# A change to a kernel

A Trainium2 kernel in Tile for eight cores. Each change is traced through the code before it is run; then its result is given, and at the end why.

## The inputs

From the reference program:

~~~python
kernel_name = 'mk_seq_preln_d1_jaxref_r8_c82277'
_drawn_inputs = setup_float32
def setup_float32(seed: int=0):
    np.random.seed(seed)
    _w = jnp.asarray
    def _L0_attn_setup():
        import jax, jax.numpy as jnp
        import numpy as np
        D_ATT_IN = 128
        NUM_HEADS = 16
        D_Q = 64
        D_V = 64
        D_MODEL = 128
        def _trunc_normal(key, shape, std):
            return jax.random.truncated_normal(key, -3.0, 3.0, shape, dtype=jnp.float32) * std
        key = jax.random.key(0)
        k_x, k_q, k_k, k_v, k_o = jax.random.split(key, 5)
        def init_w(k, out_f, in_f):
            s = np.sqrt(2.0 / (in_f + out_f))
            return _trunc_normal(k, (out_f, in_f), s)
        return {'in_features': jax.random.normal(k_x, (4, 256, D_ATT_IN), dtype=jnp.float32), 'w_q': init_w(k_q, NUM_HEADS * D_Q, D_ATT_IN), 'w_k': init_w(k_k, NUM_HEADS * D_Q, D_ATT_IN), 'w_v': init_w(k_v, NUM_HEADS * D_V, D_ATT_IN), 'w_o': init_w(k_o, D_MODEL, NUM_HEADS * D_V)}
    _L0_attn_in = _L0_attn_setup()
    def _L0_ffn_setup():
        import jax, jax.numpy as jnp
        import numpy as np
        E, K, D, H = (8, 2, 128, 256)
        B, S = (1, 128)
        def _grouped_swiglu(x_sorted, counts, w1, w2, w3):
            if hasattr(jax.lax, 'ragged_dot'):
                gs = counts.astype(jnp.int32)
                h = jax.nn.silu(jax.lax.ragged_dot(x_sorted, w1, gs)) * jax.lax.ragged_dot(x_sorted, w3, gs)
                return jax.lax.ragged_dot(h, w2, gs)
            pos = jnp.arange(x_sorted.shape[0])
            eid = jnp.searchsorted(jnp.cumsum(counts), pos, side='right')
            out = jnp.zeros((x_sorted.shape[0], w2.shape[-1]), x_sorted.dtype)
            for e in range(w1.shape[0]):
                xm = jnp.where((eid == e)[:, None], x_sorted, 0.0)
                he = jax.nn.silu(xm @ w1[e]) * (xm @ w3[e])
                out = out + he @ w2[e]
            return out
        key = jax.random.key(0)
        k0, k1, k2, k3, k4 = jax.random.split(key, 5)
        sD = 1.0 / np.sqrt(D)
        sH = 1.0 / np.sqrt(H)
        return {'hidden_states': jax.random.normal(k0, (B, S, D), jnp.float32), 'gate_w': jax.random.normal(k1, (E, D), jnp.float32) * sD, 'w1': jax.random.normal(k2, (E, D, H), jnp.float32) * sD, 'w2': jax.random.normal(k3, (E, H, D), jnp.float32) * sH, 'w3': jax.random.normal(k4, (E, D, H), jnp.float32) * sD}
    _L0_ffn_in = _L0_ffn_setup()
    _d = {'L0_attn_in_features': _L0_attn_in['in_features'], 'L0_attn_w_q': _L0_attn_in['w_q'], 'L0_attn_w_k': _L0_attn_in['w_k'], 'L0_attn_w_v': _L0_attn_in['w_v'], 'L0_attn_w_o': _L0_attn_in['w_o'], 'L0_ffn_gate_w': _L0_ffn_in['gate_w'], 'L0_ffn_w1': _L0_ffn_in['w1'], 'L0_ffn_w2': _L0_ffn_in['w2'], 'L0_ffn_w3': _L0_ffn_in['w3']}
    _x0 = _d['L0_attn_in_features']
    _d['L0_attn_in_features'] = jax.random.normal(jax.random.fold_in(jax.random.key(0), 1), (4, 1024, 128), dtype=_x0.dtype)
    del _x0
    return _d
def setup_float32(seed=0):
    import zlib
    import numpy as np
    out = dict(_drawn_inputs(seed))
    spreads = {}
    factors = {}
    for name, (base, spread) in spreads.items():
        noise = np.random.default_rng([zlib.crc32(name.encode()), seed]).standard_normal(out[name].shape)
        drawn = base * np.exp(spread * noise) if base else spread * noise
        out[name] = jnp.asarray(drawn.astype(out[name].dtype))
    for name, factor in factors.items():
        out[name] = (out[name] * factor).astype(out[name].dtype)
    return out
def setup_inputs():
    return {k: jnp.asarray(v).astype(jnp.bfloat16) for k, v in setup_float32(0).items()}
~~~

## The kernel

This version passes the check below.

~~~python
from contextlib import ExitStack
import concourse.bass as bass
from concourse import mybir
F32 = mybir.dt.float32
BF16 = mybir.dt.bfloat16
AF = mybir.ActivationFunctionType
OP = mybir.AluOpType
AX = mybir.AxisListType
ET = mybir.EngineType
NEG = -1e30
def input_shard_spec():
    return {"L0_attn_in_features": (("core_a", "core_b"), None, None)}
def kernel(tc, ins, outs):
    nc = tc.nc
    x = ins["L0_attn_in_features"]
    wq, wk, wv, wo = (ins["L0_attn_w_" + c] for c in "qkvo")
    gw, w1, w2, w3 = (ins["L0_ffn_" + c] for c in ("gate_w", "w1", "w2", "w3"))
    out = outs[0]
    act = nc.scalar.activation
    mm = nc.tensor.matmul
    vec, pool = nc.vector, nc.gpsimd
    with ExitStack() as es:
        cp = es.enter_context(tc.sbuf_pool(name="const", bufs=1))
        wp = es.enter_context(tc.sbuf_pool(name="work", bufs=10))
        psM = es.enter_context(tc.psum_pool(name="psM", bufs=1))
        psO = es.enter_context(tc.psum_pool(name="psO", bufs=2))
        psE = es.enter_context(tc.psum_pool(name="psE", bufs=3))
        psS = es.enter_context(tc.psum_pool(name="psS", bufs=2))
        xall = cp.tile([128, 4, 2, 128], BF16, name="xall")
        xr = x[0].rearrange("(t p r) d -> p t r d", t=4, r=2)
        wqs = cp.tile([128, 8, 128], BF16, name="wqs")
        wks = cp.tile([128, 8, 128], BF16, name="wks")
        wvs = cp.tile([128, 8, 128], BF16, name="wvs")
        wos = cp.tile([128, 128, 8], BF16, name="wos")
        gws = cp.tile([128, 128], BF16, name="gws")
        w1s = cp.tile([128, 8, 128, 2], BF16, name="w1s")
        w3s = cp.tile([128, 8, 128, 2], BF16, name="w3s")
        w2s = cp.tile([128, 8, 2, 128], BF16, name="w2s")
        xq = cp.tile([128, 4, 128], BF16, name="xq")
        xn = cp.tile([128, 8, 128], BF16, name="xn")
        xnT = cp.tile([128, 8, 128], BF16, name="xnT")
        A = cp.tile([128, 128], BF16, name="A")
        B = cp.tile([128, 128], BF16, name="B")
        woT = cp.tile([128, 8, 128], BF16, name="woT")
        gwT = cp.tile([128, 8], BF16, name="gwT")
        QT = cp.tile([128, 4, 128], BF16, name="QT")
        V = cp.tile([128, 8, 132], BF16, name="V")
        eps = cp.tile([128, 1], F32, name="eps")
        mhalf = cp.tile([128, 2], F32, name="mhalf")
        zero = cp.tile([128, 512], BF16, name="zero")
        ident = cp.tile([128, 128], BF16, name="ident")
        maskS = cp.tile([128, 2, 128], BF16, name="maskS")
        maskT = cp.tile([128, 2, 128], BF16, name="maskT")
        x1 = cp.tile([128, 4, 128], F32, name="x1")
        xn2 = cp.tile([128, 4, 128], BF16, name="xn2")
        xn2T = cp.tile([128, 4, 128], BF16, name="xn2T")
        wr = cp.tile([128, 4, 8], BF16, name="wr")
        rsm = cp.tile([128, 4], F32, name="rsm")
        every = cp.tile([128, 4, 8, 128], BF16, name="every")
        def bank(pl, tag, shape, dt=F32):
            return pl.tile(shape, dt, name=tag)
        def dummy(n, ap):
            for _ in range(n):
                mm(ap, zero[:, 0:128], zero[:], start=True, stop=True, skip_group_check=True)
        nc.scalar.preload_act_table_set("natural_log_exp_and_others")
        nc.sync.dma_start(out=xall[:, 0:2], in_=xr[:, 0:2])
        nc.scalar.dma_start(out=xall[:, 2:4], in_=xr[:, 2:4])
        nc.sync.dma_start(out=wks[:], in_=wk.rearrange("(p c) i -> p c i", c=8))
        nc.scalar.dma_start(out=wqs[:], in_=wq.rearrange("(p c) i -> p c i", c=8))
        nc.sync.dma_start(out=wos[:], in_=wo.rearrange("m (p c) -> m p c", c=8))
        nc.sync.dma_start(out=wvs[:], in_=wv.rearrange("(p c) i -> p c i", c=8))
        vec.memset(zero[:], 0.0)
        vec.memset(eps[:], 1e-5)
        vec.memset(V[:, :, 128:129], 1.0)
        vec.memset(gws[:], 0.0)
        nc.sync.dma_start(out=gws[0:8, :], in_=gw[:, :])
        nc.sync.dma_start(out=w1s[:], in_=w1.rearrange("e d (p c) -> d e p c", c=2))
        nc.sync.dma_start(out=w3s[:], in_=w3.rearrange("e d (p c) -> d e p c", c=2))
        nc.sync.dma_start(out=w2s[:], in_=w2.rearrange("e (p c) d -> p e c d", c=2))
        group = [list(range(8))]
        cc = es.enter_context(tc.collective(replica_groups=group, shared_outs=[every[:]], sems=4))
        xblk = [xall[:, j // 2, j % 2] for j in range(8)]
        with tc.manual_schedule(engines={ET.PE, ET.Activation, ET.DVE, ET.Pool}):
            h_ac = nc.scalar.snap(nc.scalar.partition_id() % 2, min_val=0, max_val=1)
            pool.memset(ident[:], 0.0)
            pool.affine_select(
                out=ident[:], in_=ident[:], compare_op=OP.not_equal, fill=1.0, base=0, pattern=[[-1, 128]], channel_multiplier=1
            )
            h_pl = pool.snap(pool.partition_id() % 2, min_val=0, max_val=1)
            mwS = cp.tile([128, 129], BF16, name="mwS")
            mwT = cp.tile([128, 129], BF16, name="mwT")
            pool.memset(mwS[:], 0.0)
            pool.affine_select(
                out=mwS[:], in_=mwS[:], compare_op=OP.is_ge, fill=NEG, base=0, pattern=[[-1, 129]], channel_multiplier=1
            )
            pool.memset(mwT[:], 0.0)
            pool.affine_select(
                out=mwT[:], in_=mwT[:], compare_op=OP.is_ge, fill=NEG, base=-1, pattern=[[1, 129]], channel_multiplier=-1
            )
            pool.tensor_copy(maskS[:, 0], mwS[:, 0:128])
            pool.tensor_copy(maskS[:, 1], mwS[:, bass.ds(1 - h_pl, 128)])
            pool.tensor_copy(maskT[:, 0], mwT[:, 1:129])
            pool.tensor_copy(maskT[:, 1], mwT[:, bass.ds(h_pl, 128)])
            pool.memset(mhalf[:], -0.5)
            st1 = cp.tile([128, 8, 6], F32, name="st1")
            mv1 = cp.tile([128, 8, 2], F32, name="mv1")
            ls1 = cp.tile([128, 8], F32, name="ls1")
            rs1 = cp.tile([128, 8], F32, name="rs1")
            def stats(js):
                for j in js:
                    vec.bn_stats(out=st1[:, j], in_=xblk[j])
            def aggr(js):
                for j in js:
                    vec.bn_aggr(out=mv1[:, j], in_=st1[:, j])
            def rstd(hf):
                c = slice(4 * hf, 4 * hf + 4)
                act(ls1[:, c], mv1[:, c, 1], AF.Ln, bias=eps[:])
                act(rs1[:, c], ls1[:, c], AF.Exp, scale=-0.5)
            nm1 = cp.tile([128, 8], F32, name="nm1")
            def shift(hf):
                c = slice(4 * hf, 4 * hf + 4)
                vec.scalar_tensor_tensor(nm1[:, c], mv1[:, c, 0], -1.0, rs1[:, c], OP.mult, OP.mult)
            def norm(e, js):
                for j in js:
                    e.tensor_scalar(xn[:, j], xblk[j], rs1[:, j : j + 1], nm1[:, j : j + 1], OP.mult, OP.add)
            a_ps = bank(psO, "o", [128, 128])
            wt0 = bank(psO, "o", [128, 512])
            dummy(9, wt0[:])
            stats(range(0, 4))
            aggr(range(0, 4))
            rstd(0)
            stats(range(4, 7))
            shift(0)
            norm(pool, (3,))
            norm(vec, (0, 1))
            act(xn[:, 2], xblk[2], AF.Identity, scale=rs1[:, 2:3], bias=nm1[:, 2:3])
            stats((7,))
            aggr(range(4, 8))
            for c in range(8):
                mm(a_ps[:], wqs[:, c], wks[:, c], start=c == 0, stop=c == 7)
            act(A[:], a_ps[:], AF.Copy, scale=1.0 / 32.0)
            t0 = bank(psM, "m", [128, 4, 128], BF16)
            for j in (0, 1, 2, 3):
                nc.tensor.transpose(t0[:, j], xn[:, j], ident[:])
            vec.tensor_copy(xnT[:, 0:4], t0[:])
            rstd(1)
            q0 = bank(psE, "e", [128, 2, 2, 128])
            mm(q0[:].rearrange("d t r q -> d (t r q)"), A[:], xnT[:, 0:4], start=True, stop=True)
            def q_copy(hf, q):
                nc.scalar.copy(
                    QT[:, 2 * hf : 2 * hf + 2], q[:, :, bass.ds(h_ac, 1), :].rearrange("d t a q -> d t (a q)")
                )
            q_copy(0, q0)
            shift(1)
            norm(pool, (7,))
            norm(vec, (4, 5, 6))
            pool.tensor_copy(xq[:], xall[:, :, bass.ds(h_pl, 1), :].rearrange("p t a d -> p t (a d)"))
            def scores(t, b):
                nk = 2 * t + 2
                n = min(4, nk - b)
                last = b + n == nk
                s = bank(psS, "s", [128, 4, 128])
                mm(s[:, 0:n], QT[:, t], xnT[:, b : b + n], start=True, stop=not last)
                if last:
                    mm(s[:, n - 2 : n], ident[:], maskS[:], start=False, stop=True)
                return s
            mx = cp.tile([128, 4, 2], F32, name="mx")
            ngm = cp.tile([128, 4], BF16, name="ngm")
            def rowmax(t, b, s):
                n = min(4, 2 * t + 2 - b)
                dst = mx[:, t, b // 4 : b // 4 + 1] if t >= 2 else ngm[:, t : t + 1]
                vec.tensor_reduce(dst, s[:, 0:n].rearrange("q j k -> q (j k)"), AX.X, OP.max, negate=True)
                if b == 4:
                    vec.tensor_tensor(ngm[:, t : t + 1], mx[:, t, 0:1], mx[:, t, 1:2], OP.min)
            def scores_t(t, b):
                nk = 2 * t + 2
                n = min(4, nk - b)
                st = bank(psE, "e", [128, 4, 128])
                for j in range(n):
                    mm(st[:, j], xnT[:, b + j], QT[:, t], start=j == 0, stop=False, skip_group_check=True)
                if b + n == nk:
                    mm(st[:, n - 2 : n], ident[:], maskT[:], start=False, stop=False, skip_group_check=True)
                return st
            def sub_max(t, b, st):
                n = min(4, 2 * t + 2 - b)
                mm(
                    st[:, 0:n],
                    ngm[:, t : t + 1].to_broadcast([128, 128]),
                    ident[:].unsqueeze(1).to_broadcast([128, n, 128]),
                    start=False,
                    stop=True,
                    skip_group_check=True,
                )
            pts = [cp.tile([128, 2 * t + 2, 128], BF16, name="pt%d" % t) for t in range(4)]
            def probs(t, b, st):
                n = min(4, 2 * t + 2 - b)
                act(pts[t][:, b : b + n], st[:, 0:n], AF.Exp)
            def attend(t):
                nk = 2 * t + 2
                o = bank(psO, "o", [128, 129])
                for j in range(nk):
                    mm(o[:], pts[t][:, j], V[:, j, 0:129], start=j == 0, stop=j == nk - 1)
                return o
            rds = [cp.tile([128, 1], F32, name="rd%d" % t) for t in range(4)]
            def denom(t, o):
                vec.reciprocal(rds[t][:], o[:, 128:129])
            def residual(t, o):
                vec.scalar_tensor_tensor(x1[:, t], o[:, 0:128], rds[t][:], xq[:, t], OP.mult, OP.add)
            def values(j0):
                v = bank(psM, "m", [128, 4, 128])
                for j in range(4):
                    mm(v[:, j], xnT[:, j0 + j], B[:], start=j == 0, stop=j == 3, skip_group_check=True)
                nc.scalar.copy(V[:, j0 : j0 + 4, 0:128], v[:])
            wa_ps = bank(psM, "m", [128, 4, 128], BF16)
            for c in range(4):
                nc.tensor.transpose(wa_ps[:, c], wos[:, :, c], ident[:])
            wb_ps = bank(psO, "o", [128, 4, 128], BF16)
            for c in range(4):
                nc.tensor.transpose(wb_ps[:, c], wos[:, :, 4 + c], ident[:])
            s0 = scores(0, 0)
            vec.tensor_copy(woT[:, 0:4], wa_ps[:])
            nc.scalar.copy(woT[:, 4:8], wb_ps[:])
            t1 = bank(psO, "o", [128, 4, 128], BF16)
            for j in range(4):
                nc.tensor.transpose(t1[:, j], xn[:, 4 + j], ident[:])
            s1 = scores(1, 0)
            rowmax(0, 0, s0)
            vec.tensor_copy(xnT[:, 4:8], t1[:])
            rowmax(1, 0, s1)
            b_ps = bank(psO, "o", [128, 128])
            for c in range(8):
                mm(b_ps[:], wvs[:, c], woT[:, c], start=c == 0, stop=c == 7)
            nc.scalar.copy(B[:], b_ps[:])
            q1 = bank(psE, "e", [128, 2, 2, 128])
            mm(q1[:].rearrange("d t r q -> d (t r q)"), A[:], xnT[:, 4:8], start=True, stop=True)
            q_copy(1, q1)
            st0 = scores_t(0, 0)
            sub_max(0, 0, st0)
            probs(0, 0, st0)
            values(0)
            g_ps = bank(psO, "o", [128, 128], BF16)
            nc.tensor.transpose(g_ps[:], gws[:], ident[:])
            vec.tensor_copy(gwT[:], g_ps[:, 0:8])
            s2a = scores(2, 0)
            rowmax(2, 0, s2a)
            s2b = scores(2, 4)
            rowmax(2, 4, s2b)
            st1_ = scores_t(1, 0)
            o0 = attend(0)
            sub_max(1, 0, st1_)
            probs(1, 0, st1_)
            s3a = scores(3, 0)
            denom(0, o0)
            residual(0, o0)
            s3b = scores(3, 4)
            rowmax(3, 0, s3a)
            st2a = scores_t(2, 0)
            o1 = attend(1)
            denom(1, o1)
            residual(1, o1)
            st2b = scores_t(2, 4)
            sub_max(2, 0, st2a)
            sub_max(2, 4, st2b)
            probs(2, 0, st2a)
            probs(2, 4, st2b)
            st2 = cp.tile([128, 4, 6], F32, name="st2")
            mv2 = cp.tile([128, 4, 2], F32, name="mv2")
            rs2 = cp.tile([128, 4], F32, name="rs2")
            def ln2_stats(hf):
                for t in (2 * hf, 2 * hf + 1):
                    vec.bn_stats(out=st2[:, t], in_=x1[:, t])
                for t in (2 * hf, 2 * hf + 1):
                    vec.bn_aggr(out=mv2[:, t], in_=st2[:, t])
                c = slice(2 * hf, 2 * hf + 2)
                if hf == 0:
                    act(rs2[:, c], mv2[:, c, 1], AF.Ln, bias=eps[:])
                    act(rs2[:, c], rs2[:, c], AF.Exp, scale=-0.5)
                else:
                    pool.tensor_scalar(rs2[:, c], mv2[:, c, 1], 1e-5, None, OP.add)
                    pool.tensor_tensor(rs2[:, c], rs2[:, c], mhalf[:], OP.pow)
            def ln2_apply(hf):
                for e, t in ((vec, 2 * hf), (vec, 2 * hf + 1)):
                    e.tensor_scalar(xn2[:, t], x1[:, t], mv2[:, t, 0:1], rs2[:, t : t + 1], OP.subtract, OP.mult)
            def ln2_turn(hf):
                tt = bank(psM, "m", [128, 2, 128], BF16)
                for u in range(2):
                    nc.tensor.transpose(tt[:, u], xn2[:, 2 * hf + u], ident[:])
                return tt
            def logits(hf):
                l = bank(psM, "m", [128, 2, 8])
                for u in range(2):
                    mm(l[:, u], xn2T[:, 2 * hf + u], gwT[:], start=u == 0, stop=u == 1, skip_group_check=True)
                return l
            def route_a(hf, l):
                k = str(hf)
                top = cp.tile([128, 2, 8], F32, name="top" + k)
                df = cp.tile([128, 2, 8], F32, name="df" + k)
                sl = cp.tile([128, 2, 8], F32, name="sl" + k)
                th = cp.tile([128, 2, 8], F32, name="th" + k)
                for u in range(2):
                    vec.max(out=top[:, u], in_=l[:, u])
                vec.tensor_tensor(df[:], l[:], top[:, :, 0:1].to_broadcast([128, 2, 8]), OP.subtract)
                vec.tensor_tensor(sl[:], l[:], top[:, :, 1:2].to_broadcast([128, 2, 8]), OP.is_ge)
                if hf == 0:
                    act(th[:], df[:], AF.Exp)
                else:
                    act(th[:], df[:], AF.Tanh, scale=0.5)
                return th, sl
            def route_b(hf, th, sl):
                k = str(hf)
                w = wr[:, 2 * hf : 2 * hf + 2]
                if hf == 0:
                    vec.tensor_tensor(w, th[:], sl[:], OP.mult)
                    return th
                ex = cp.tile([128, 2, 8], F32, name="ex" + k)
                dn = cp.tile([128, 2, 8], F32, name="dn" + k)
                vec.tensor_scalar(dn[:], th[:], -1.0, 1.0, OP.mult, OP.add)
                vec.reciprocal(dn[:], dn[:])
                vec.scalar_tensor_tensor(ex[:], th[:], 1.0, dn[:], OP.add, OP.mult)
                vec.tensor_tensor(w, ex[:], sl[:], OP.mult)
                return ex
            def route_sum(hf, ex):
                r = rsm[:, 2 * hf : 2 * hf + 2]
                vec.tensor_reduce(r, ex[:], AX.X, OP.add)
                vec.reciprocal(r, r)
            dg = [cp.tile([128, 8, 128], BF16, name="dg%d" % t) for t in range(4)]
            xw = [cp.tile([128, 8, 128], BF16, name="xw%d" % t) for t in range(4)]
            def diag(t, e0, e1, e):
                n = e1 - e0
                e.tensor_tensor(
                    dg[t][:, e0:e1],
                    ident[:].unsqueeze(1).to_broadcast([128, n, 128]),
                    wr[:, t, e0:e1].unsqueeze(2).to_broadcast([128, n, 128]),
                    OP.mult,
                )
            def weigh(t, e0, e1, copy, pre=0, where=(psE, "e")):
                ps = bank(*where, [128, 4, 128])
                dummy(pre, ps[:].rearrange("p e q -> p (e q)"))
                n = e1 - e0
                mm(ps[:, 0:n], xn2[:, t], dg[t][:, e0:e1], start=True, stop=True)
                copy(xw[t][:, e0:e1], ps[:, 0:n])
            ln2_stats(0)
            rowmax(3, 4, s3b)
            st3a = scores_t(3, 0)
            values(4)
            st3b = scores_t(3, 4)
            sub_max(3, 0, st3a)
            sub_max(3, 4, st3b)
            ln2_apply(0)
            probs(3, 0, st3a)
            probs(3, 4, st3b)
            tt = ln2_turn(0)
            vec.tensor_copy(xn2T[:, 0:2], tt[:])
            o2 = attend(2)
            l0 = logits(0)
            r0 = route_a(0, l0)
            o3 = attend(3)
            denom(2, o2)
            nc.scalar.preload_act_table_set("silu_and_others")
            w0 = route_b(0, *r0)
            denom(3, o3)
            def up(t, k, ws, rhs, pl, tag):
                h = bank(pl, tag, [128, 2, 2, 128])
                for e in range(2):
                    for c in range(2):
                        mm(
                            h[:, e, c],
                            ws[:, 2 * k + e, :, c],
                            rhs(2 * k + e),
                            start=e == 0 and c == 0,
                            stop=e == 1 and c == 1,
                            skip_group_check=True,
                        )
                return h
            def up1(t, k):
                h = up(t, k, w1s, lambda e: xn2T[:, t], psE, "e")
                s = wp.tile([128, 2, 2, 128], BF16, name="s")
                act(s[:], h[:], AF.Silu)
                return s
            def up3(t, k, s):
                h = up(t, k, w3s, lambda e: xw[t][:, e], psS, "s")
                g = wp.tile([128, 2, 2, 128], BF16, name="g")
                vec.tensor_tensor(g[:], h[:], s[:], OP.mult)
                return g
            def down(y, k, g):
                for e in range(2):
                    for c in range(2):
                        mm(
                            y[:],
                            g[:, e, c],
                            w2s[:, 2 * k + e, c],
                            start=k == 0 and e == 0 and c == 0,
                            stop=k == 3 and e == 1 and c == 1,
                        )
            outv = out.rearrange("b (t p hh) d -> t p b (hh d)", t=4, hh=2)
            def finish(t, y):
                mine = cp.tile([128, 128], BF16, name="mine%d" % t)
                vec.scalar_tensor_tensor(mine[:], y[:], rsm[:, t : t + 1], x1[:, t], OP.mult, OP.add)
                inc = cc.remote_dma_broadcast_einops(
                    every[:, t], mine[:], remote_sem=cc.sems[t], repeat="R p f -> S p R f"
                )
                cc.wait_inc(cc.sems[t], inc, acquire=[every[:, t]])
                nc.sync.dma_start(out=outv[t], in_=every[:, t].rearrange("p (b hh) d -> p b (hh d)", hh=2))
            state = {}
            def apply1():
                ln2_apply(1)
            def turn1():
                tt1 = ln2_turn(1)
                vec.tensor_copy(xn2T[:, 2:4], tt1[:])
            def route1a():
                state["r"] = route_a(1, logits(1))
            def route1b():
                state["w"] = route_b(1, *state["r"])
                diag(2, 0, 2, vec)
                diag(2, 2, 4, pool)
                diag(2, 4, 8, pool)
                diag(3, 0, 4, pool)
                diag(3, 4, 8, pool)
            def route1c():
                route_sum(1, state["w"])
                route_sum(0, w0)
            steps = [(t, k) for t in range(4) for k in range(4)]
            ss, gs, ys = {}, {}, {}
            sc = nc.scalar.copy
            LEAD = 3
            diag(0, 0, 2, vec)
            diag(0, 2, 4, pool)
            diag(0, 4, 8, pool)
            ss[0] = up1(*steps[0])
            residual(2, o2)
            residual(3, o3)
            ss[1] = up1(*steps[1])
            vcopy = nc.vector.tensor_copy
            weigh(0, 0, 2, vcopy, 2, where=(psS, "s"))
            ln2_stats(1)
            weigh(0, 2, 4, sc, where=(psM, "m"))
            diag(1, 0, 4, pool)
            diag(1, 4, 8, pool)
            ss[2] = up1(*steps[2])
            hooks = {
                0: [lambda: weigh(0, 4, 8, sc)],
                1: [apply1],
                2: [turn1, lambda: weigh(1, 0, 4, sc)],
                3: [route1a, lambda: weigh(1, 4, 8, sc)],
                4: [route1b],
                5: [route1c],
                7: [lambda: weigh(2, 0, 2, sc)],
                8: [lambda: weigh(2, 2, 4, sc)],
                9: [lambda: weigh(2, 4, 8, sc)],
                11: [lambda: weigh(3, 0, 4, sc)],
                12: [lambda: weigh(3, 4, 8, sc)],
            }
            nxt = LEAD
            for i in range(len(steps) + 2):
                if i < len(steps):
                    t, k = steps[i]
                    gs[i] = up3(t, k, ss.pop(i))
                if i == len(steps) - 2:
                    finish(2, ys[2])
                for h in hooks.get(i, ()):
                    h()
                if nxt < len(steps):
                    ss[nxt] = up1(*steps[nxt])
                    nxt += 1
                if i >= 2:
                    t, k = steps[i - 2]
                    if k == 0:
                        ys[t] = bank(psO, "o", [128, 128])
                    down(ys[t], k, gs.pop(i - 2))
                    if k == 3 and t != 2:
                        finish(t, ys[t])
~~~

## The check

Each version is built for the chip and then run in the instruction-level simulator with its race detector on. The run must end, and the outputs must be finite and agree with the reference within bounds. A version can fail by a data race, a semaphore race, a deadlock, NaN or inf, wrong values, a read of memory that it has not written, or a refusal by the build. The simulator fills memory that was never written with NaN and refuses most reads of bytes that still belong to an earlier tile. Tile gives a tile its slot at its first write; tiles of one tag take their slots in the order in which the code first writes them, while other ready work may be reordered; a deadlock over slots is found when the kernel is built.

## Change 1, to the kernel above

~~~diff
--- before.py
+++ after.py
@@ -291,38 +291,35 @@
                 for u in range(2):
                     mm(l[:, u], xn2T[:, 2 * hf + u], gwT[:], start=u == 0, stop=u == 1, skip_group_check=True)
                 return l
+            top = cp.tile([128, 4, 8], F32, name="top")
+            df = cp.tile([128, 4, 8], F32, name="df")
+            sl = cp.tile([128, 4, 8], F32, name="sl")
+            th = cp.tile([128, 2, 8], F32, name="th")
+            dn = cp.tile([128, 2, 8], F32, name="dn")
+            ex = cp.tile([128, 4, 8], F32, name="ex")
             def route_a(hf, l):
-                k = str(hf)
-                top = cp.tile([128, 2, 8], F32, name="top" + k)
-                df = cp.tile([128, 2, 8], F32, name="df" + k)
-                sl = cp.tile([128, 2, 8], F32, name="sl" + k)
-                th = cp.tile([128, 2, 8], F32, name="th" + k)
+                c = slice(2 * hf, 2 * hf + 2)
                 for u in range(2):
-                    vec.max(out=top[:, u], in_=l[:, u])
-                vec.tensor_tensor(df[:], l[:], top[:, :, 0:1].to_broadcast([128, 2, 8]), OP.subtract)
-                vec.tensor_tensor(sl[:], l[:], top[:, :, 1:2].to_broadcast([128, 2, 8]), OP.is_ge)
+                    vec.max(out=top[:, 2 * hf + u], in_=l[:, u])
+                vec.tensor_tensor(df[:, c], l[:], top[:, c, 0:1].to_broadcast([128, 2, 8]), OP.subtract)
+                vec.tensor_tensor(sl[:, c], l[:], top[:, c, 1:2].to_broadcast([128, 2, 8]), OP.is_ge)
                 if hf == 0:
-                    act(th[:], df[:], AF.Exp)
+                    act(ex[:, c], df[:, c], AF.Exp)
                 else:
-                    act(th[:], df[:], AF.Tanh, scale=0.5)
-                return th, sl
-            def route_b(hf, th, sl):
-                k = str(hf)
-                w = wr[:, 2 * hf : 2 * hf + 2]
+                    act(th[:], df[:, c], AF.Tanh, scale=0.5)
+            def route_b(hf):
                 if hf == 0:
-                    vec.tensor_tensor(w, th[:], sl[:], OP.mult)
-                    return th
-                ex = cp.tile([128, 2, 8], F32, name="ex" + k)
-                dn = cp.tile([128, 2, 8], F32, name="dn" + k)
-                vec.tensor_scalar(dn[:], th[:], -1.0, 1.0, OP.mult, OP.add)
+                    vec.tensor_tensor(wr[:, 0:2], ex[:, 0:2], sl[:, 0:2], OP.mult)
+                    return
+                act(dn[:], th[:], AF.Copy, scale=-1.0, bias=1.0)
                 vec.reciprocal(dn[:], dn[:])
-                vec.scalar_tensor_tensor(ex[:], th[:], 1.0, dn[:], OP.add, OP.mult)
-                vec.tensor_tensor(w, ex[:], sl[:], OP.mult)
-                return ex
-            def route_sum(hf, ex):
-                r = rsm[:, 2 * hf : 2 * hf + 2]
-                vec.tensor_reduce(r, ex[:], AX.X, OP.add)
-                vec.reciprocal(r, r)
+                pool.tensor_scalar(th[:], th[:], 1.0, None, OP.add)
+                pool.tensor_tensor(ex[:, 2:4], th[:], dn[:], OP.mult)
+                pool.tensor_tensor(wr[:, 2:4], ex[:, 2:4], sl[:, 2:4], OP.mult)
+            def route_sum(hf):
+                c = slice(2 * hf, 2 * hf + 2)
+                vec.tensor_reduce(rsm[:, c], ex[:, c], AX.X, OP.add)
+                vec.reciprocal(rsm[:, c], rsm[:, c])
             dg = [cp.tile([128, 8, 128], BF16, name="dg%d" % t) for t in range(4)]
             xw = [cp.tile([128, 8, 128], BF16, name="xw%d" % t) for t in range(4)]
             def diag(t, e0, e1, e):
@@ -353,11 +350,11 @@
             vec.tensor_copy(xn2T[:, 0:2], tt[:])
             o2 = attend(2)
             l0 = logits(0)
-            r0 = route_a(0, l0)
+            route_a(0, l0)
             o3 = attend(3)
             denom(2, o2)
             nc.scalar.preload_act_table_set("silu_and_others")
-            w0 = route_b(0, *r0)
+            route_b(0)
             denom(3, o3)
             def up(t, k, ws, rhs, pl, tag):
                 h = bank(pl, tag, [128, 2, 2, 128])
@@ -408,32 +405,41 @@
                 tt1 = ln2_turn(1)
                 vec.tensor_copy(xn2T[:, 2:4], tt1[:])
             def route1a():
-                state["r"] = route_a(1, logits(1))
+                route_a(1, logits(1))
             def route1b():
-                state["w"] = route_b(1, *state["r"])
-                diag(2, 0, 2, vec)
+                route_b(1)
+                diag(2, 0, 2, pool)
                 diag(2, 2, 4, pool)
                 diag(2, 4, 8, pool)
                 diag(3, 0, 4, pool)
                 diag(3, 4, 8, pool)
-            def route1c():
-                route_sum(1, state["w"])
-                route_sum(0, w0)
+            def spread(t, e0, where):
+                ps = bank(*where, [128, 2, 128])
+                for i in range(2):
+                    e = e0 + i
+                    mm(
+                        ps[:, i],
+                        wr[:, t, e : e + 1].to_broadcast([128, 128]),
+                        ident[:],
+                        start=i == 0,
+                        stop=i == 1,
+                        skip_group_check=True,
+                    )
+                vec.tensor_tensor(
+                    xw[t][:, e0 : e0 + 2], ps[:], xn2T[:, t].unsqueeze(1).to_broadcast([128, 2, 128]), OP.mult
+                )
             steps = [(t, k) for t in range(4) for k in range(4)]
             ss, gs, ys = {}, {}, {}
             sc = nc.scalar.copy
             LEAD = 3
-            diag(0, 0, 2, vec)
-            diag(0, 2, 4, pool)
             diag(0, 4, 8, pool)
             ss[0] = up1(*steps[0])
+            ss[1] = up1(*steps[1])
             residual(2, o2)
+            spread(0, 0, (psS, "s"))
+            spread(0, 2, (psM, "m"))
             residual(3, o3)
-            ss[1] = up1(*steps[1])
-            vcopy = nc.vector.tensor_copy
-            weigh(0, 0, 2, vcopy, 2, where=(psS, "s"))
             ln2_stats(1)
-            weigh(0, 2, 4, sc, where=(psM, "m"))
             diag(1, 0, 4, pool)
             diag(1, 4, 8, pool)
             ss[2] = up1(*steps[2])
@@ -442,13 +448,12 @@
                 1: [apply1],
                 2: [turn1, lambda: weigh(1, 0, 4, sc)],
                 3: [route1a, lambda: weigh(1, 4, 8, sc)],
-                4: [route1b],
-                5: [route1c],
-                7: [lambda: weigh(2, 0, 2, sc)],
-                8: [lambda: weigh(2, 2, 4, sc)],
-                9: [lambda: weigh(2, 4, 8, sc)],
-                11: [lambda: weigh(3, 0, 4, sc)],
-                12: [lambda: weigh(3, 4, 8, sc)],
+                4: [lambda: route_sum(0), route1b],
+                6: [lambda: weigh(2, 0, 2, sc)],
+                7: [lambda: weigh(2, 2, 4, sc), lambda: route_sum(1)],
+                8: [lambda: weigh(2, 4, 8, sc)],
+                10: [lambda: weigh(3, 0, 4, sc)],
+                11: [lambda: weigh(3, 4, 8, sc)],
             }
             nxt = LEAD
             for i in range(len(steps) + 2):
~~~

### Trace

1. Hunks in order.
- Hunk 1: `top`, `df`, `sl`, `ex` become single [128,4,8] F32 tiles and `th`, `dn` single [128,2,8] tiles, in `cp`. `route_a` writes half `c` of `top`, `df` and `sl`, and of `ex` when `hf == 0`. `route_b(1)` moves `dn` to the scalar engine and the add, product and `wr` write to Pool. `route_sum` reads `ex[:, c]`.
- Hunk 2: the call sites lose `r0` and `w0`.
- Hunk 3: `diag(2, 0, 2)` moves to Pool; `route1c` goes; `spread` arrives with one "s" and one "m" PSUM tile; `diag(0,0,2)`, `diag(0,2,4)`, `weigh(0,0,2)` and `weigh(0,2,4)` go; `up1(1)` precedes `residual(2)`.
- Hunk 4: `route_sum(0)` goes to hook 4, `route_sum(1)` to 7, and the `weigh` calls of t=2 and t=3 move one trip earlier.

2. Names. `w0`, `state["w"]`, `vcopy` and `route1c` lose their definitions or their use; does a reader remain? `vcopy` had one user, the removed `weigh(0, 0, 2, ...)`. `w0` was read only in `route1c`. `state` stays as an unused dict. `sc` is still defined before the hooks. No other tile carries the tags `top`, `df`, `sl`, `th`, `dn` or `ex`, so each has one tile in its one slot and no rotation.

3. First writes against reads for half 0. `vec.max(out=top[:, 2 * hf + u], ...)` fills rows 0 and 1 with 8 values each; `df[:, 0:2]` and `sl[:, 0:2]` follow. `act(ex[:, c], df[:, c], AF.Exp)` writes `ex[:, 0:2]`. `route_b(0)` reads `ex[:, 0:2]` and `sl[:, 0:2]`, both written. `route_sum(0)` in hook 4 reduces `ex[:, 0:2]` to `rsm[:, 0:2]`. Shapes are [128,2,8] to [128,2], as before.

4. Half 1. `act(th[:], df[:, c], AF.Tanh, scale=0.5)` writes all of `th`. Then `act(dn[:], th[:], AF.Copy, scale=-1.0, bias=1.0)` gives 1 - th. Is an immediate bias legal here? The Trainium skill's ScalarE page states out = func(scale * in + bias), with immediate scale and bias among the measured forms, and lists copy as a filler present in every table set, so `silu_and_others` serves it. How the builder takes a nonzero float bias for Copy is not printed. This leaves a small residue of doubt, not a finding.

5. `pool.tensor_scalar(th[:], th[:], 1.0, None, OP.add)` overwrites `th` while the scalar engine may still read it for `dn`. That is a write after a read of a tracked tile, and Tile orders it. Both are traced in that order, so `dn` sees the old `th`. Then `ex[:, 2:4] = (1+th)*dn` waits for the Vector `reciprocal`. Value: (1+tanh(d/2))/(1-tanh(d/2)) = exp(d). Since d <= 0, tanh <= 0 and dn lies between 1 and 2, so there is no division by zero.

6. Pool operands: `th`, `dn`, `ex`, `sl`, `wr`, `ident` and `dg[2]` are all SBUF. No PSUM tile reaches Pool. Pool reads its own previous output on the same partitions, so the warning about Q7 cores reading another core's partitions does not apply to these elementwise operations.

7. `spread` arithmetic. Stationary `wr[:, t, e : e + 1].to_broadcast([128, 128])` is [p, m] = wr[p,e]; moving is `ident`. Output[m, n] = sum over p of wr[p,e]*ident[p,n] = wr[n,e]. So `ps[d, i, q]` = wr[q, e0+i], and the Vector product with `xn2T[d, q]` gives wr[q,e]*xn2[q,d]. The old `weigh` gave sum over p of xn2[p,d]*ident[p,q]*wr[p,e], which is the same. In the old path the bf16 diagonal product passed through F32 and was rounded once; here wr is carried exactly in F32 and the product is rounded once to bf16. The values agree.

8. Accumulation flags: i=0 uses `start=True`, clearing the bits of the bank and writing columns 0-127; i=1 has `start=False` on columns 128-255, whose bits are clear. The Trainium skill's PSUM page says a matmul without first_mm overwrites where the bit is clear. Nothing stale is added. The output is 256 F32, half a bank. The Vector product has one PSUM input, `ps`, and one SBUF input, within the limit of one.

9. Coverage of `xw[0]`: `spread(0, 0)` writes experts 0-1, `spread(0, 2)` writes 2-3, and hook 0's `weigh(0, 4, 8, sc)` writes 4-7 from `dg[0][:, 4:8]`, which `diag(0, 4, 8, pool)` fills. `up3` at i=0 reads 0-1, i=1 reads 2-3, i=2 reads 4-5. All are written first. The unused `dg[0][:, 0:4]` is never read.

10. Hook timing for t=2, 3. `up3` runs before the hooks of its trip. i=8 needs `xw[2]` 0-1: hook 6. i=9 needs 2-3: hook 7. i=10 needs 4-5: hook 8. i=12 needs `xw[3]` 0-1 and i=13 needs 2-3: hook 10. i=14 needs 4-5: hook 11. `dg[2]` and `dg[3]` are traced in hook 4. `xn2[:, 2]` comes from `apply1` in hook 1.

11. `rsm` before `finish`: `finish(0, ...)` falls at i=5 and `finish(1, ...)` at i=9, after hook 4. `finish(2, ...)` at i=14 and `finish(3, ...)` at i=17 come after hook 7. No column is read unwritten.

12. Slots: could the new order deadlock? Tag "s": `s3a`, `s3b`, `spread(0,0)`, then `up3(0)`; `rowmax(3, 0)` and `rowmax(3, 4)` freed the first two long before. Tag "m": `l0`, `spread(0,2)`, `ln2_turn(1)`, `logits(1)`; `l0` is freed by `route_a(0)` on Vector, ahead of the spread products in that queue. Tag "e": `st3a`, `st3b`, `up1(0)`, `up1(1)`, `up1(2)`, `weigh(0,4,8)`; each is freed by the scalar engine in the same order. Tag "o": `o2`, `o3` are freed by the two residuals, traced before `ys[0]` at i=2. In every case the releasing instruction is traced before the next tile's first write, so trace order satisfies all waits.

13. Cross-queue check at hook 4: the scalar `dn` needs its own Tanh; the Vector `reciprocal` needs `dn`; Pool needs the `reciprocal`; the PE needs Pool's `dg[2]` only in hook 6. Vector has no earlier entry waiting on that PE work. At the new start, Vector's `residual(2)` and then the spread product wait on PE, whose preceding `up1(0)` and `up1(1)` wait only on `probs` releases. No cycle.

14. The removed `dummy` pair wrote only a PSUM tile that `weigh` then overwrote, so no wait or value goes with it. The collective calls and the `cc.sems[t]` order 0, 1, 2, 3 are untouched. SBUF growth is negligible.

15. Weighing: no hunk leaves an unwritten read, an unordered pair or a slot cycle. The riskiest new access is Pool's in-place `th` against the scalar engine's read for `dn`, closed by step 5's trace order under Tile's tracking. The remaining doubt is the Copy with immediate bias 1.0. The forecast is a pass.

Verdict before the run: it passes the check (chance of passing: 89 in 100).

### Result

The version passed the check.

## Why change 1 passed

A near version read memory that it had not written, or went out of bounds:

~~~text
concourse.bass_interp.WorkerFailure: Worker process crashed during simulation: 1 (exit code 1), 2 (exit code 1), 3 (exit code 1), 4 (exit code 1), 5 (exit code 1), 6 (exit code 1), 7 (exit code 1), 8 (exit code 1)
Worker 1 raised RuntimeError: Attempt to read data for sbuf tensor rsm_140 (id: 34) accessed memory that's uninitialized
(The other workers' errors are in this exception's `raised`, and on stderr.)
~~~

From that version to this one:

~~~diff
--- before.py
+++ after.py
@@ -317,7 +317,8 @@
                 pool.tensor_tensor(ex[:, 2:4], th[:], dn[:], OP.mult)
                 pool.tensor_tensor(wr[:, 2:4], ex[:, 2:4], sl[:, 2:4], OP.mult)
-            def route_sum():
-                vec.tensor_reduce(rsm[:], ex[:], AX.X, OP.add)
-                vec.reciprocal(rsm[:], rsm[:])
+            def route_sum(hf):
+                c = slice(2 * hf, 2 * hf + 2)
+                vec.tensor_reduce(rsm[:, c], ex[:, c], AX.X, OP.add)
+                vec.reciprocal(rsm[:, c], rsm[:, c])
             dg = [cp.tile([128, 8, 128], BF16, name="dg%d" % t) for t in range(4)]
             xw = [cp.tile([128, 8, 128], BF16, name="xw%d" % t) for t in range(4)]
@@ -448,7 +449,7 @@
                 2: [turn1, lambda: weigh(1, 0, 4, sc)],
                 3: [route1a, lambda: weigh(1, 4, 8, sc)],
-                4: [route1b],
-                6: [route_sum, lambda: weigh(2, 0, 2, sc)],
-                7: [lambda: weigh(2, 2, 4, sc)],
+                4: [lambda: route_sum(0), route1b],
+                6: [lambda: weigh(2, 0, 2, sc)],
+                7: [lambda: weigh(2, 2, 4, sc), lambda: route_sum(1)],
                 8: [lambda: weigh(2, 4, 8, sc)],
                 10: [lambda: weigh(3, 0, 4, sc)],
~~~

The place most easily broken is the reciprocal sum `rsm`. `finish(t, ys[t])` reads `rsm[:, t : t + 1]`, and the code sets the first such read: `down` runs for `steps[i - 2]`, so k = 3 of t = 0 comes at i = 5. Each trip runs its hooks before its `down`. `4: [lambda: route_sum(0), route1b]` therefore writes `rsm[:, 0:2]` one trip earlier, from `ex[:, 0:2]`, which `act(ex[:, c], df[:, c], AF.Exp)` filled. `route_sum(1)` in hook 7 covers t = 2 at i = 14 and t = 3 at i = 17; t = 1 at i = 9 uses the first half.

The near version had one whole-tile `route_sum` in hook 6, `vec.tensor_reduce(rsm[:], ex[:], AX.X, OP.add)`. That is traced after `finish(0, ...)`, so column 0 had no writer yet, and the message names `rsm_140` as uninitialized. The column is inferred; the message does not print it.

The rule comes from the check and the code: a read needs an earlier write in trace order. Splitting the sum by halves lets half 0 run without `ex[:, 2:4]`, which exists only after `route1b`.

The trace in hindsight. The forecast was right, and step 11 decided it: `finish(0, ...)` at i=5 after hook 4, recounted and correct.

Step 13 is false in "wait only on `probs` releases": `up1(0)` and `up1(1)` also read `xn2T[:, t]`, written by Vector, and `w1s`, loaded by DMA. The Vector copy is traced earlier, so no cycle follows.

Step 14 is false in "that `weigh` then overwrote": `dummy` wrote 512 columns and `weigh(0, 0, 2, ...)` overwrote 256. The other 256 had no reader, so the removal is still harmless.

The result settles step 4's doubt about Copy with bias 1.0, for the build and simulator only; no run on the chip is shown.

To carry over. When a reduction is split or moved between the hooks of a software-pipelined loop, compute the trip of each consumer's first read and check that the hook writing that column is traced earlier.
